# Start-up and last trips of a five-engine graph-attention pipeline: weight splitting interleaved with the first two batches, per-weight waits on the tensor engine, and the final score and bias work issued earlier

A Trainium2 kernel in raw Bass, reviewed for correctness before it was run.

## The reference

~~~python
import numpy as np
import jax
import jax.numpy as jnp
def _softmax(x, axis=-1):
    return jax.nn.softmax(x, axis=axis)
def _gelu(x):
    return jax.nn.gelu(x, approximate=True)
def _silu(x):
    return jax.nn.silu(x)
def _sigmoid(x):
    return jax.nn.sigmoid(x)
def _layernorm(x, axis=-1, eps=1e-05):
    m = jnp.mean(x, axis=axis, keepdims=True)
    v = jnp.var(x, axis=axis, keepdims=True)
    return (x - m) / jnp.sqrt(v + eps)
def _scatter_add(tgt, idx, src, axis=0):
    return tgt.at[idx].add(src)
def _segment_sum(src, seg, n):
    return jax.ops.segment_sum(src, seg, n)
kernel_name = 'mk_adj_preln_d1_adj_r2_38cd06'
def setup_inputs(seed: int=0):
    np.random.seed(seed)
    _w = jnp.asarray
    def _rec_inputs():
        import jax
        import jax.numpy as jnp
        _gk = jax.random.key(seed)
        x = 7.22e-05 + 1 * jax.random.normal(jax.random.fold_in(_gk, 1), (128, 128, 512), jnp.float32)
        _a = jax.random.bernoulli(jax.random.fold_in(_gk, 2), 0.03125, (128, 128, 128))
        _a = jnp.logical_or(_a, jnp.swapaxes(_a, -1, -2))
        _a = jnp.logical_or(_a, jnp.eye(128, dtype=bool))
        _af = _a.astype(jnp.float32)
        _af = _af * jax.random.uniform(jax.random.fold_in(_gk, 3), (128, 128, 128), jnp.float32, 0.05, 4.42607)
        adj = _af
        return (x, adj)
    x, adj = _rec_inputs()
    def _L0_gnn_setup():
        import jax, jax.numpy as jnp
        import numpy as np
        NUM_HEADS = 16
        key = jax.random.key(seed)
        ks = jax.random.split(key, 7)
        B, N, D = (16, 256, 512)
        return {'x': jax.random.normal(ks[0], (B, N, D), dtype=jnp.float32), 'spatial_encoding': jax.random.normal(ks[1], (B, N, N), dtype=jnp.float32), 'edge_encoding': jax.random.normal(ks[2], (B, N, N), dtype=jnp.float32), 'Wq': jax.random.normal(ks[3], (D, D), dtype=jnp.float32) * D ** (-0.5), 'Wk': jax.random.normal(ks[4], (D, D), dtype=jnp.float32) * D ** (-0.5), 'Wv': jax.random.normal(ks[5], (D, D), dtype=jnp.float32) * D ** (-0.5), 'Wo': jax.random.normal(ks[6], (D, D), dtype=jnp.float32) * D ** (-0.5)}
    _L0_gnn_all = _L0_gnn_setup()
    _L0_gnn_in = {k: v for k, v in _L0_gnn_all.items() if k in ('Wq', 'Wk', 'Wv', 'Wo')}
    del _L0_gnn_all
    return {'x': x, 'adj': adj, 'L0_gnn_Wq': _L0_gnn_in['Wq'], 'L0_gnn_Wk': _L0_gnn_in['Wk'], 'L0_gnn_Wv': _L0_gnn_in['Wv'], 'L0_gnn_Wo': _L0_gnn_in['Wo']}
def reference(x, adj, L0_gnn_Wq, L0_gnn_Wk, L0_gnn_Wv, L0_gnn_Wo):
    import jax
    import jax.numpy as jnp
    def _L0_gnn_ref(x, spatial_encoding, edge_encoding, Wq, Wk, Wv, Wo):
        import jax, jax.numpy as jnp
        import numpy as np
        NUM_HEADS = 16
        B, N, D = x.shape
        H = NUM_HEADS
        hd = D // H
        scale = D ** (-0.5)
        def split_heads(t):
            return t.reshape(B, N, H, hd).transpose(0, 2, 1, 3)
        q = split_heads(x @ Wq.T)
        k = split_heads(x @ Wk.T)
        v = split_heads(x @ Wv.T)
        bias = (spatial_encoding + edge_encoding)[:, None]
        a = jnp.einsum('bhnd,bhmd->bhnm', q, k) * scale + bias
        row_nonzero = jnp.any(a != 0, axis=-1, keepdims=True)
        a = jnp.where(row_nonzero, a, -jnp.inf)
        p = jax.nn.softmax(a, axis=-1)
        p = jnp.where(jnp.isnan(p), 0.0, p)
        o = jnp.einsum('bhnm,bhmd->bhnd', p, v)
        o = o.transpose(0, 2, 1, 3).reshape(B, N, D)
        return o @ Wo.T
    h = jnp.maximum(_layernorm(x, axis=-1), 0.0)
    x = x + _L0_gnn_ref(h, adj, adj, L0_gnn_Wq, L0_gnn_Wk, L0_gnn_Wv, L0_gnn_Wo)
    return x
_drawn_inputs = setup_inputs
def setup_inputs(seed=0):
    import zlib
    import numpy as np
    out = dict(_drawn_inputs(seed))
    spreads = {}
    factors = {'L0_gnn_Wq': 2.917, 'L0_gnn_Wk': 2.876}
    for name, (base, spread) in spreads.items():
        noise = np.random.default_rng([zlib.crc32(name.encode()), seed]).standard_normal(out[name].shape)
        drawn = base * np.exp(spread * noise) if base else spread * noise
        out[name] = jnp.asarray(drawn.astype(out[name].dtype))
    for name, factor in factors.items():
        out[name] = (out[name] * factor).astype(out[name].dtype)
    return out
~~~

## The kernel before

This version passed the check below.

~~~python
from contextlib import ExitStack
import concourse.bass as bass
from concourse import mybir
ALU = mybir.AluOpType
ACT = mybir.ActivationFunctionType
AX = mybir.AxisListType
F32 = mybir.dt.float32
F32R = mybir.dt.float32r
P = 128
HEADS = 16
BODY = 4
LEAD = 5
EPS = 1e-5
class Batch:
    def __init__(self, base, offset):
        self.base, self.offset = base, offset
        self.ahead, self.place = divmod(offset, BODY)
        self.group = base + self.ahead
    def __add__(self, k):
        return Batch(self.base, self.offset + k)
    def __sub__(self, k):
        return Batch(self.base, self.offset - k)
    def count(self, per_batch, more=0):
        return self.base * (BODY * per_batch) + (self.offset * per_batch + more)
    def within(self, n):
        return not isinstance(self.base, int) or 0 <= BODY * self.base + self.offset < n
    @property
    def parity(self):
        return self.place % 2
    @property
    def pair_parity(self):
        return self.place // 2
    @property
    def of_pair(self):
        return self - self.parity
    @property
    def of_group(self):
        return self - self.place
def preln_graph_attention(nc, x, adj, wqT, wkT, wvT, woT, out):
    B, N, D = x.shape
    assert N == P and D % P == 0 and B % BODY == 0
    HD = D // HEADS
    KC = D // P
    R = P // HD
    assert HEADS == R * KC
    SCALE = float(D) ** -0.5
    PAIR = 2 * N
    BLK = 32
    Q = N // BLK
    MOVES = [(i, j) for i in range(Q) for j in range(Q)]
    MOVED = 16 * len(MOVES)
    FIRST, LAST = 1, B // BODY - 2
    ctx = ExitStack()
    def sb(name, shape, dt=F32):
        return ctx.enter_context(nc.sbuf_tensor(name, shape, dt))
    def sem(name):
        return ctx.enter_context(nc.semaphore(name))
    x_of = x.rearrange("(g s) n d -> g s n d", s=BODY)
    adj_of = adj.rearrange("(g s) n m -> g s n m", s=BODY)
    out_of = out.rearrange("(g s) n d -> g s n d", s=BODY)
    with ctx:
        W_NAMES = ("q", "k", "v", "o")
        w_hi = [sb(f"w_hi_{n}", [P, KC, D], F32R) for n in W_NAMES]
        w_lo = [sb(f"w_lo_{n}", [P, KC, D], F32R) for n in W_NAMES]
        xs = sb("xs", [P, 2, BODY, D])
        adjs = sb("adjs", [P, BODY, N])
        adj2 = sb("adj2", [P, 2, N])
        stats = sb("stats", [P, 2, 6])
        moments = sb("moments", [P, 2, 2])
        rstd = sb("rstd", [P, 2, 2])
        hn = sb("hn", [P, 2, D])
        h_hi = [sb(f"h_hi{i}", [P, KC, PAIR], F32R) for i in range(2)]
        h_lo = [sb(f"h_lo{i}", [P, KC, PAIR], F32R) for i in range(2)]
        qk = sb("qk", [P, 2, KC, 2, PAIR])
        vs = sb("vs", [P, BODY, D])
        a = sb("a", [P, HEADS, N])
        pr = sb("pr", [P, HEADS, N])
        blocks = [sb(f"blocks{i}", [P, Q, HEADS, BLK]) for i in range(2)]
        prT = [sb(f"prT{i}", [P, Q, HEADS, BLK]) for i in range(2)]
        negmax = sb("negmax", [P, 2, HEADS])
        absmax = sb("absmax", [P, 2, HEADS])
        sums = sb("sums", [P, 2, HEADS])
        inv = sb("inv", [P, HEADS])
        inv_live = sb("inv_live", [P, 2, HEADS])
        o_hi = sb("o_hi", [P, KC, N], F32R)
        o_lo = sb("o_lo", [P, KC, N], F32R)
        y = sb("y", [P, 2, D])
        ident = sb("ident", [P, P])
        consts = sb("consts", [P, 2])
        stage = [pr[:].rearrange("p h n -> p (h n)"), a[:].rearrange("p h n -> p (h n)"),
                 blocks[0][:].rearrange("p j h n -> p (j h n)"), prT[0][:].rearrange("p i h n -> p (i h n)")]
        quad = [ctx.enter_context(nc.psum_tensor(f"quad{r}", [P, KC, N], F32)) for r in range(R)]
        bank_a = ctx.enter_context(nc.psum_tensor("bank_a", [P, D], F32))
        bank_b = ctx.enter_context(nc.psum_tensor("bank_b", [P, D], F32))
        bank_c = ctx.enter_context(nc.psum_tensor("bank_c", [P, D], F32))
        bank_o = ctx.enter_context(nc.psum_tensor("bank_o", [P, KC, N], F32))
        bank_t = bank_b[:].rearrange("p (c n) -> p c n", c=KC)
        w_in = [sem(f"w_in{i}") for i in range(4)]
        w_high = sem("w_high")
        w_low = sem("w_low")
        x_in = [sem(f"x_in{i}") for i in range(BODY)]
        adj_in = [sem(f"adj_in{i}") for i in range(BODY)]
        out_done = [sem(f"out_done{i}") for i in range(2)]
        ident_set = sem("ident_set")
        const_set = sem("const_set")
        scores_ready = sem("scores_ready")
        qk_ready = sem("qk_ready")
        v_ready = sem("v_ready")
        oT_ready = sem("oT_ready")
        rows_ready = sem("rows_ready")
        hT_ready = sem("hT_ready")
        qk_saved = sem("qk_saved")
        v_saved = sem("v_saved")
        oT_high = sem("oT_high")
        hT_high = sem("hT_high")
        exps = sem("exps")
        stats_done = sem("stats_done")
        moments_done = sem("moments_done")
        h_normed = sem("h_normed")
        biased = sem("biased")
        max_done = sem("max_done")
        abs_done = sem("abs_done")
        inv_done = sem("inv_done")
        inv_live_done = sem("inv_live_done")
        blocks_turned = sem("blocks_turned")
        oT_low = sem("oT_low")
        hT_low = sem("hT_low")
        y_done = sem("y_done")
        blocks_moved = [sem(f"blocks_moved{i}") for i in range(2)]
        adj_doubled = sem("adj_doubled")
        var_eps = sem("var_eps")
        rstd_done = sem("rstd_done")
        normed = sem("normed")
        block = ctx.enter_context(nc.Block())
        def x_ring(b, halves):
            return xs[:, halves[b.ahead % 2], b.place, :]
        def steps(eng, step, weight=None):
            for n in range(-LEAD, BODY * FIRST):
                if weight and n == 2 - LEAD:
                    weight(0)
                    weight(1)
                    weight(2)
                if weight and n == -1:
                    weight(3)
                step(Batch(0, n), (0, 1))
            with eng.Fori(FIRST, LAST, 1) as g:
                halves = (eng.snap(g % 2), eng.snap(1 - g % 2)) if step.__name__ == "step_x" else None
                for s in range(BODY):
                    step(Batch(g, s), halves)
            for n in range(BODY * LAST, B + 1):
                step(Batch(0, n), (0, 1))
        @block.sync
        def _(sp):
            def load_weight(i, src):
                sp.dma_start(stage[i].rearrange("p (c n) -> p c n", c=KC),
                             src.rearrange("(c p) n -> p c n", p=P)).then_inc(w_in[i], 16)
            def load_x(b, halves=(0, 1)):
                sp.dma_start(x_ring(b, halves), x_of[b.group, b.place]).then_inc(x_in[b.place], 16)
            def load_adj(b):
                sp.dma_start(adjs[:, b.place, :], adj_of[b.group, b.place]).then_inc(adj_in[b.place], 16)
            load_x(Batch(0, 0))
            load_x(Batch(0, 1))
            load_weight(0, wqT)
            load_weight(1, wkT)
            load_x(Batch(0, 2))
            load_x(Batch(0, 3))
            load_weight(2, wvT)
            for n in range(BODY):
                load_adj(Batch(0, n))
            load_weight(3, woT)
            for n in range(BODY, 2 * BODY):
                sp.wait_ge(stats_done, n - BODY + 1)
                load_x(Batch(0, n))
            for n in range(BODY, BODY + 2):
                sp.wait_ge(adj_doubled, n - BODY + 1)
                load_adj(Batch(0, n))
            def step_x(t, halves):
                if t.within(B):
                    sp.wait_ge(blocks_turned, t.count(2, 2))
                    if (t - 2).within(B):
                        sp.wait_ge(oT_ready, (t - 1).count(1))
                    for i, j in MOVES:
                        sp.dma_start(prT[t.parity][BLK * j:BLK * j + BLK, i, :, :],
                                     blocks[t.parity][BLK * i:BLK * i + BLK, j, :, :]
                                     ).then_inc(blocks_moved[t.parity], 16)
                u = t - 1
                if u.within(B):
                    sp.wait_ge(y_done, u.count(1, 1))
                    sp.dma_start(out_of[u.group, u.place], y[:, u.parity, :]).then_inc(out_done[u.parity], 16)
                    b = u + 2 * BODY
                    if b.within(B):
                        load_x(b, halves)
                b = t + (BODY + 2)
                if t.within(B) and b.within(B):
                    sp.wait_ge(adj_doubled, (b - BODY).count(1, 1))
                    load_adj(b)
            steps(sp, step_x)
            sp.wait_ge(out_done[0], 16 * (B // 2))
            sp.wait_ge(out_done[1], 16 * (B // 2))
        @block.tensor
        def _(pe):
            def product3(dst, hi_l, lo_l, hi_r, lo_r, chunks=range(KC)):
                for k in chunks:
                    pe.matmul(dst, hi_l(k), hi_r(k), start=(k == 0), stop=False)
                    pe.matmul(dst, hi_l(k), lo_r(k), start=False, stop=False)
                    last = pe.matmul(dst, lo_l(k), hi_r(k), start=False, stop=(k == KC - 1))
                return last
            def scores(b, chunks):
                if 0 in chunks:
                    pe.wait_ge(qk_saved, b.of_pair.count(2, 4))
                if 0 in chunks and (b - 1).within(B):
                    pe.wait_ge(biased, b.count(4))
                tok = slice(b.parity * N, b.parity * N + N)
                for c in chunks:
                    for r in range(R):
                        rows = slice(HD * r, HD * r + HD)
                        last = pe.matmul(quad[r][:, c, :], qk[rows, b.pair_parity, c, 0, tok],
                                         qk[rows, b.pair_parity, c, 1, tok], start=True, stop=True)
                if KC - 1 in chunks:
                    last.then_inc(scores_ready, 1)
            def qk_chunk(b, half, bank):
                c = 2 * b.parity + half
                hi, lo = h_hi[b.pair_parity], h_lo[b.pair_parity]
                cols = slice(P * c, P * c + P)
                for i in range(2):
                    last = product3(bank[:, i * PAIR:(i + 1) * PAIR],
                                    lambda k: w_hi[i][:, k, cols], lambda k: w_lo[i][:, k, cols],
                                    lambda k: hi[:, k, :], lambda k: lo[:, k, :])
                last.then_inc(qk_ready, 1)
            def step(t, _):
                b = t + 1
                if b.within(B):
                    scores(b, range(KC // 2))
                u = t - 1
                b = t + 3
                if b.within(B):
                    if not (b - 1).within(B):
                        pe.wait_ge(w_high, 3)
                        pe.wait_ge(w_low, 3)
                    pe.wait_ge(hT_low, b.of_pair.count(1, 2))
                    if (u - 1).within(B):
                        pe.wait_ge(y_done, u.count(1))
                    elif (b - 1).within(B):
                        pe.wait_ge(qk_saved, b.count(2, -1))
                    qk_chunk(b, 0, bank_a)
                if u.within(B):
                    pe.wait_ge(blocks_moved[u.parity], (u - u.parity).count(MOVED // 2, MOVED))
                    for c in range(KC):
                        for r in range(R):
                            f = P * c + HD * r
                            last = pe.matmul(bank_o[HD * r:HD * r + HD, c, :], vs[:, u.place, f:f + HD],
                                             prT[u.parity][:, :, KC * r + c, :], start=True, stop=True)
                    last.then_inc(oT_ready, 1)
                b = t + 1
                if b.within(B):
                    scores(b, range(KC // 2, KC))
                b = t + 3
                if b.within(B):
                    if (t + LEAD - 1).within(B):
                        pe.wait_ge(hT_low, t.count(1, LEAD))
                    elif (b - 1).within(B):
                        pe.wait_ge(qk_saved, b.count(2))
                    qk_chunk(b, 1, bank_b)
                if u.within(B):
                    if not (u - 1).within(B):
                        pe.wait_ge(w_high, 4)
                        pe.wait_ge(w_low, 4)
                    pe.wait_ge(oT_low, u.count(1, 1))
                    if (t + 3).within(B):
                        pe.wait_ge(qk_saved, (t + 3).count(2, 1))
                    else:
                        pe.wait_ge(y_done, u.count(1))
                    product3(bank_a[:], lambda k: o_hi[:, k, :], lambda k: o_lo[:, k, :],
                             lambda k: w_hi[3][:, k, :], lambda k: w_lo[3][:, k, :]).then_inc(rows_ready, 1)
                b = t + LEAD
                if b.within(B):
                    if not (b - 1).within(B):
                        pe.wait_ge(ident_set, 2)
                    pe.wait_ge(h_normed, b.count(1, 1))
                    if (t + 3).within(B):
                        pe.wait_ge(qk_saved, (t + 3).count(2, 2))
                    elif (b - 1).within(B):
                        pe.wait_ge(hT_low, b.count(1))
                    for k in range(KC):
                        last = pe.transpose(bank_t[:, k, :], hn[:, b.parity, P * k:P * k + P], ident[:])
                    last.then_inc(hT_ready, 1)
                b = t + 3
                if b.within(B):
                    if (b - 1).within(B):
                        pe.wait_ge(v_saved, b.count(1))
                    hi, lo = h_hi[b.pair_parity], h_lo[b.pair_parity]
                    tok = slice(b.parity * N, b.parity * N + N)
                    product3(bank_c[:], lambda k: hi[:, k, tok], lambda k: lo[:, k, tok],
                             lambda k: w_hi[2][:, k, :], lambda k: w_lo[2][:, k, :]).then_inc(v_ready, 1)
            steps(pe, step)
        @block.scalar
        def _(act):
            def exponentials(b, groups):
                for r in groups:
                    if r == 0 and not (b - 1).within(B):
                        act.wait_ge(w_low, len(W_NAMES))
                    if r == 0 and (b - 1).within(B):
                        act.wait_ge(blocks_turned, b.count(2))
                    if r % 2 == 0:
                        act.wait_ge(max_done, b.count(2, r // 2 + 1))
                    for c in range(KC):
                        i = KC * r + c
                        last = nc.scalar.activation(pr[:, i, :], a[:, i, :], ACT.Exp,
                                                    bias=negmax[:, b.parity, i:i + 1], scale=1.0,
                                                    accum_out=sums[:, b.parity, i:i + 1])
                    last.then_inc(exps, 1)
            def save_qk(b, half, bank):
                c = 2 * b.parity + half
                act.wait_ge(qk_ready, b.count(2, half + 1))
                nc.scalar.copy(qk[:, b.pair_parity, c, :, :].rearrange("p i n -> p (i n)"),
                               bank[:]).then_inc(qk_saved, 1)
            def high_weight(i):
                act.wait_ge(w_in[i], 16)
                nc.scalar.copy(w_hi[i][:].rearrange("p c n -> p (c n)"), stage[i]).then_inc(w_high, 1)
            def step(t, _):
                if t.within(B):
                    exponentials(t, (3,))
                b = t + 2
                if b.within(B):
                    act.wait_ge(v_ready, b.count(1, 1))
                    nc.scalar.copy(vs[:, b.place, :], bank_c[:]).then_inc(v_saved, 1)
                b = t + 3
                if b.within(B):
                    save_qk(b, 0, bank_a)
                u = t - 1
                if u.within(B):
                    act.wait_ge(oT_ready, u.count(1, 1))
                    nc.scalar.copy(o_hi[:], bank_o[:]).then_inc(oT_high, 1)
                b = t + 3
                if b.within(B):
                    save_qk(b, 1, bank_b)
                b = t + 1
                if b.within(B):
                    exponentials(b, (0, 1))
                b = t + LEAD
                if b.within(B):
                    act.wait_ge(hT_ready, b.count(1, 1))
                    tok = slice(b.parity * N, b.parity * N + N)
                    nc.scalar.activation(h_hi[b.pair_parity][:, :, tok], bank_t, ACT.Relu).then_inc(hT_high, 1)
                b = t + 1
                if b.within(B):
                    exponentials(b, (2,))
            steps(act, step, high_weight)
        @block.vector
        def _(dve):
            def low_weight(i):
                dve.wait_ge(w_high, i + 1)
                nc.vector.tensor_tensor(w_lo[i][:].rearrange("p c n -> p (c n)"), stage[i],
                                        w_hi[i][:].rearrange("p c n -> p (c n)").bitcast(F32),
                                        ALU.subtract).then_inc(w_low, 1)
            def reciprocals(b, part):
                cols = slice(part * HEADS // 2, (part + 1) * HEADS // 2)
                dve.wait_ge(exps, b.count(4, 2 * part + 2))
                nc.vector.reciprocal(inv[:, cols], sums[:, b.parity, cols]).then_inc(inv_done, 1)
            def live_rows_only(b, part):
                cols = slice(part * HEADS // 2, (part + 1) * HEADS // 2)
                dve.wait_ge(abs_done, b.count(2, part + 1))
                dve.wait_ge(inv_done, b.count(2, part + 1))
                nc.vector.scalar_tensor_tensor(out=inv_live[:, b.parity, cols], in0=absmax[:, b.parity, cols],
                                               scalar=0.0, in1=inv[:, cols], op0=ALU.not_equal,
                                               op1=ALU.mult).then_inc(inv_live_done, 1)
            def turn_blocks(b, part):
                heads = slice(part * HEADS // 2, (part + 1) * HEADS // 2)
                dve.wait_ge(normed, b.count(4, 2 * part + 2))
                if part == 0 and (b - 2).within(B):
                    dve.wait_ge(blocks_moved[b.parity], (b - 2 - b.parity).count(MOVED // 2, MOVED))
                nc.vector.transpose(blocks[b.parity][:, :, heads, :].rearrange("p j h q -> p h j q"),
                                    pr[:, heads, :].rearrange("p h (j m) -> p h j m", j=Q)).then_inc(blocks_turned, 1)
            def bias(b, groups):
                for r in groups:
                    nc.vector.scalar_tensor_tensor(
                        out=a[:, KC * r:KC * r + KC, :], in0=quad[r][:], scalar=SCALE,
                        in1=adj2[:, b.parity:b.parity + 1, :].to_broadcast([P, KC, N]),
                        op0=ALU.mult, op1=ALU.add).then_inc(biased, 1)
            def row_max(b, part):
                heads = slice(part * HEADS // 2, (part + 1) * HEADS // 2)
                dve.wait_ge(biased, b.count(4, 2 * part + 2))
                nc.vector.tensor_reduce(negmax[:, b.parity, heads], a[:, heads, :], AX.X, ALU.max,
                                        negate=True).then_inc(max_done, 1)
            def row_absmax(b, part):
                heads = slice(part * HEADS // 2, (part + 1) * HEADS // 2)
                nc.vector.tensor_reduce(absmax[:, b.parity, heads], a[:, heads, :], AX.X, ALU.max,
                                        apply_absolute_value=True).then_inc(abs_done, 1)
            def step_x(t, halves):
                b = t + LEAD
                if t.within(B):
                    turn_blocks(t, 0)
                if b.within(B):
                    dve.wait_ge(x_in[b.place], b.of_group.count(4, 16))
                if t.within(B):
                    reciprocals(t, 1)
                if b.within(B):
                    nc.vector.bn_stats(stats[:, b.parity, :], x_ring(b, halves)).then_inc(stats_done, 1)
                    dve.wait_ge(stats_done, b.count(1, 1))
                if t.within(B):
                    live_rows_only(t, 1)
                if b.within(B):
                    nc.vector.bn_aggr(moments[:, b.parity, :], stats[:, b.parity, :]).then_inc(moments_done, 1)
                if t.within(B):
                    turn_blocks(t, 1)
                if b.within(B):
                    dve.wait_ge(rstd_done, b.count(1, 1))
                    if (b - 2).within(B):
                        dve.wait_ge(hT_ready, (b - 2).count(1, 1))
                    nc.vector.tensor_scalar(hn[:, b.parity, :], x_ring(b, halves), moments[:, b.parity, 0:1],
                                            rstd[:, b.parity, 1:2], ALU.subtract, ALU.mult).then_inc(h_normed, 1)
                u = t - 1
                if u.within(B):
                    dve.wait_ge(oT_high, u.count(1, 1))
                    nc.vector.tensor_tensor(o_lo[:], bank_o[:], o_hi[:].bitcast(F32), ALU.subtract).then_inc(oT_low, 1)
                b = t + 1
                if b.within(B):
                    dve.wait_ge(scores_ready, b.count(1, 1))
                    dve.wait_ge(adj_doubled, b.count(1, 1))
                    if (b - 1).within(B):
                        dve.wait_ge(exps, b.count(4))
                    bias(b, (0, 1))
                    row_max(b, 0)
                    bias(b, (2, 3))
                    row_max(b, 1)
                    row_absmax(b, 0)
                    reciprocals(b, 0)
                    live_rows_only(b, 0)
                    row_absmax(b, 1)
                if u.within(B):
                    dve.wait_ge(rows_ready, u.count(1, 1))
                    if (u - 2).within(B):
                        dve.wait_ge(out_done[u.parity], (u - 2 - u.parity).count(8, 16))
                    nc.vector.tensor_tensor(y[:, u.parity, :], bank_a[:], x_ring(u, halves), ALU.add).then_inc(y_done, 1)
                b = t + LEAD
                if b.within(B):
                    dve.wait_ge(hT_high, b.count(1, 1))
                    tok = slice(b.parity * N, b.parity * N + N)
                    nc.vector.scalar_tensor_tensor(out=h_lo[b.pair_parity][:, :, tok], in0=bank_t, scalar=0.0,
                                                   in1=h_hi[b.pair_parity][:, :, tok].bitcast(F32),
                                                   op0=ALU.max, op1=ALU.subtract).then_inc(hT_low, 1)
            steps(dve, step_x, low_weight)
        @block.gpsimd
        def _(pool):
            nc.gpsimd.memset(ident[:], 0.0).then_inc(ident_set, 1)
            pool.wait_ge(ident_set, 1)
            nc.gpsimd.affine_select(out=ident[:], in_=ident[:], compare_op=ALU.not_equal, fill=1.0, base=0,
                                    pattern=[[-1, P]], channel_multiplier=1).then_inc(ident_set, 1)
            nc.gpsimd.memset(consts[:, 0:1], EPS).then_inc(const_set, 1)
            nc.gpsimd.memset(consts[:, 1:2], -0.5).then_inc(const_set, 1)
            pool.wait_ge(const_set, 2)
            def double_adj(b):
                pool.wait_ge(adj_in[b.place], b.of_group.count(4, 16))
                if (b - 2).within(B):
                    pool.wait_ge(biased, (b - 2).count(4, 4))
                nc.gpsimd.tensor_tensor(adj2[:, b.parity, :], adjs[:, b.place, :], adjs[:, b.place, :],
                                        ALU.add).then_inc(adj_doubled, 1)
            def normalise(b, groups):
                for r in groups:
                    if r % 2 == 0:
                        pool.wait_ge(inv_live_done, b.count(2, r // 2 + 1))
                    heads = slice(KC * r, KC * r + KC)
                    nc.gpsimd.tensor_tensor(pr[:, heads, :], pr[:, heads, :],
                                            inv_live[:, b.parity, heads].unsqueeze(2).to_broadcast([P, KC, N]),
                                            ALU.mult).then_inc(normed, 1)
            def step(t, _):
                if t.within(B):
                    normalise(t, (2, 3))
                b = t + LEAD
                if b.within(B):
                    pool.wait_ge(moments_done, b.count(1, 1))
                    nc.gpsimd.tensor_tensor(rstd[:, b.parity, 0:1], moments[:, b.parity, 1:2], consts[:, 0:1],
                                            ALU.add).then_inc(var_eps, 1)
                    pool.wait_ge(var_eps, b.count(1, 1))
                    nc.gpsimd.tensor_tensor(rstd[:, b.parity, 1:2], rstd[:, b.parity, 0:1], consts[:, 1:2],
                                            ALU.pow).then_inc(rstd_done, 1)
                b = t + 2
                if b.within(B):
                    double_adj(b)
                b = t + 1
                if b.within(B):
                    normalise(b, (0, 1))
            steps(pool, step)
_INS = ["x", "adj", "L0_gnn_Wq", "L0_gnn_Wk", "L0_gnn_Wv", "L0_gnn_Wo"]
def kernel(**inputs):
    import numpy as np
    import concourse.bacc as bacc
    from concourse.bass_utils import run_bass_kernel_spmd
    nc = bacc.Bacc("TRN2", target_bir_lowering=False, num_devices=1)
    arrays, args = {}, []
    for name in _INS:
        a = np.asarray(inputs[name])
        a = np.ascontiguousarray(a.T if a.ndim == 2 else a)
        arrays[f"in_{name}"] = a
        args.append(nc.dram_tensor(f"in_{name}", a.shape, mybir.dt.from_np(a.dtype), kind="ExternalInput").ap())
    shape = inputs["x"].shape
    args.append(nc.dram_tensor("out_0", shape, F32, kind="ExternalOutput").ap())
    preln_graph_attention(nc, *args)
    r = run_bass_kernel_spmd(nc, [arrays], core_ids=[0])
    return r.results[0]["out_0"]
~~~

## The change

The change shortens the pipeline's fill and drain. At the start, the ScalarE and VectorE streams interleave the high/low weight split with the first two batches' normalisation and transposed-activation split, and TensorE waits for each weight only where it is first used. At the end, where no Q/K products remain to interleave, TensorE issues all score chunks of the next batch at the head of the step, and VectorE biases and maximises the first half of the heads before turning the second half of the current batch. The steady-state order is meant to stay as it was, with repeated code moved into helpers.

~~~diff
--- before.py
+++ after.py
@@ -133,19 +133,15 @@
         normed = sem("normed")
         block = ctx.enter_context(nc.Block())
         def x_ring(b, halves):
             return xs[:, halves[b.ahead % 2], b.place, :]
-        def steps(eng, step, weight=None):
-            for n in range(-LEAD, BODY * FIRST):
-                if weight and n == 2 - LEAD:
-                    weight(0)
-                    weight(1)
-                    weight(2)
-                if weight and n == -1:
-                    weight(3)
+        def steps(eng, step, first=-LEAD, output_weight=None, uses_x_ring=False):
+            for n in range(first, BODY * FIRST):
+                if output_weight and n == -1:
+                    output_weight(3)
                 step(Batch(0, n), (0, 1))
             with eng.Fori(FIRST, LAST, 1) as g:
-                halves = (eng.snap(g % 2), eng.snap(1 - g % 2)) if step.__name__ == "step_x" else None
+                halves = (eng.snap(g % 2), eng.snap(1 - g % 2)) if uses_x_ring else None
                 for s in range(BODY):
                     step(Batch(g, s), halves)
             for n in range(BODY * LAST, B + 1):
                 step(Batch(0, n), (0, 1))
@@ -173,9 +169,9 @@
                 load_x(Batch(0, n))
             for n in range(BODY, BODY + 2):
                 sp.wait_ge(adj_doubled, n - BODY + 1)
                 load_adj(Batch(0, n))
-            def step_x(t, halves):
+            def step(t, halves):
                 if t.within(B):
                     sp.wait_ge(blocks_turned, t.count(2, 2))
                     if (t - 2).within(B):
                         sp.wait_ge(oT_ready, (t - 1).count(1))
@@ -193,9 +189,9 @@
                 b = t + (BODY + 2)
                 if t.within(B) and b.within(B):
                     sp.wait_ge(adj_doubled, (b - BODY).count(1, 1))
                     load_adj(b)
-            steps(sp, step_x)
+            steps(sp, step, uses_x_ring=True)
             sp.wait_ge(out_done[0], 16 * (B // 2))
             sp.wait_ge(out_done[1], 16 * (B // 2))
         @block.tensor
         def _(pe):
@@ -222,22 +218,21 @@
                 c = 2 * b.parity + half
                 hi, lo = h_hi[b.pair_parity], h_lo[b.pair_parity]
                 cols = slice(P * c, P * c + P)
                 for i in range(2):
+                    if half == 0 and not (b - 1).within(B):
+                        pe.wait_ge(w_low, i + 1)
                     last = product3(bank[:, i * PAIR:(i + 1) * PAIR],
                                     lambda k: w_hi[i][:, k, cols], lambda k: w_lo[i][:, k, cols],
                                     lambda k: hi[:, k, :], lambda k: lo[:, k, :])
                 last.then_inc(qk_ready, 1)
             def step(t, _):
                 b = t + 1
                 if b.within(B):
-                    scores(b, range(KC // 2))
+                    scores(b, range(KC // 2) if (t + 3).within(B) else range(KC))
                 u = t - 1
                 b = t + 3
                 if b.within(B):
-                    if not (b - 1).within(B):
-                        pe.wait_ge(w_high, 3)
-                        pe.wait_ge(w_low, 3)
                     pe.wait_ge(hT_low, b.of_pair.count(1, 2))
                     if (u - 1).within(B):
                         pe.wait_ge(y_done, u.count(1))
                     elif (b - 1).within(B):
@@ -251,9 +246,9 @@
                             last = pe.matmul(bank_o[HD * r:HD * r + HD, c, :], vs[:, u.place, f:f + HD],
                                              prT[u.parity][:, :, KC * r + c, :], start=True, stop=True)
                     last.then_inc(oT_ready, 1)
                 b = t + 1
-                if b.within(B):
+                if b.within(B) and (t + 3).within(B):
                     scores(b, range(KC // 2, KC))
                 b = t + 3
                 if b.within(B):
                     if (t + LEAD - 1).within(B):
@@ -262,9 +257,8 @@
                         pe.wait_ge(qk_saved, b.count(2))
                     qk_chunk(b, 1, bank_b)
                 if u.within(B):
                     if not (u - 1).within(B):
-                        pe.wait_ge(w_high, 4)
                         pe.wait_ge(w_low, 4)
                     pe.wait_ge(oT_low, u.count(1, 1))
                     if (t + 3).within(B):
                         pe.wait_ge(qk_saved, (t + 3).count(2, 1))
@@ -287,8 +281,10 @@
                 b = t + 3
                 if b.within(B):
                     if (b - 1).within(B):
                         pe.wait_ge(v_saved, b.count(1))
+                    else:
+                        pe.wait_ge(w_low, 3)
                     hi, lo = h_hi[b.pair_parity], h_lo[b.pair_parity]
                     tok = slice(b.parity * N, b.parity * N + N)
                     product3(bank_c[:], lambda k: hi[:, k, tok], lambda k: lo[:, k, tok],
                              lambda k: w_hi[2][:, k, :], lambda k: w_lo[2][:, k, :]).then_inc(v_ready, 1)
@@ -313,8 +309,12 @@
                 c = 2 * b.parity + half
                 act.wait_ge(qk_ready, b.count(2, half + 1))
                 nc.scalar.copy(qk[:, b.pair_parity, c, :, :].rearrange("p i n -> p (i n)"),
                                bank[:]).then_inc(qk_saved, 1)
+            def high_hT(b):
+                act.wait_ge(hT_ready, b.count(1, 1))
+                tok = slice(b.parity * N, b.parity * N + N)
+                nc.scalar.activation(h_hi[b.pair_parity][:, :, tok], bank_t, ACT.Relu).then_inc(hT_high, 1)
             def high_weight(i):
                 act.wait_ge(w_in[i], 16)
                 nc.scalar.copy(w_hi[i][:].rearrange("p c n -> p (c n)"), stage[i]).then_inc(w_high, 1)
             def step(t, _):
@@ -336,24 +336,42 @@
                     save_qk(b, 1, bank_b)
                 b = t + 1
                 if b.within(B):
                     exponentials(b, (0, 1))
-                b = t + LEAD
-                if b.within(B):
-                    act.wait_ge(hT_ready, b.count(1, 1))
-                    tok = slice(b.parity * N, b.parity * N + N)
-                    nc.scalar.activation(h_hi[b.pair_parity][:, :, tok], bank_t, ACT.Relu).then_inc(hT_high, 1)
+                if (t + LEAD).within(B):
+                    high_hT(t + LEAD)
                 b = t + 1
                 if b.within(B):
                     exponentials(b, (2,))
-            steps(act, step, high_weight)
+            high_hT(Batch(0, 0))
+            high_weight(0)
+            high_hT(Batch(0, 1))
+            high_weight(1)
+            high_weight(2)
+            steps(act, step, first=2 - LEAD, output_weight=high_weight)
         @block.vector
         def _(dve):
             def low_weight(i):
                 dve.wait_ge(w_high, i + 1)
                 nc.vector.tensor_tensor(w_lo[i][:].rearrange("p c n -> p (c n)"), stage[i],
                                         w_hi[i][:].rearrange("p c n -> p (c n)").bitcast(F32),
                                         ALU.subtract).then_inc(w_low, 1)
+            def statistics(b, halves):
+                nc.vector.bn_stats(stats[:, b.parity, :], x_ring(b, halves)).then_inc(stats_done, 1)
+            def aggregate(b):
+                nc.vector.bn_aggr(moments[:, b.parity, :], stats[:, b.parity, :]).then_inc(moments_done, 1)
+            def norm_rows(b, halves):
+                dve.wait_ge(rstd_done, b.count(1, 1))
+                if (b - 2).within(B):
+                    dve.wait_ge(hT_ready, (b - 2).count(1, 1))
+                nc.vector.tensor_scalar(hn[:, b.parity, :], x_ring(b, halves), moments[:, b.parity, 0:1],
+                                        rstd[:, b.parity, 1:2], ALU.subtract, ALU.mult).then_inc(h_normed, 1)
+            def low_hT(b):
+                dve.wait_ge(hT_high, b.count(1, 1))
+                tok = slice(b.parity * N, b.parity * N + N)
+                nc.vector.scalar_tensor_tensor(out=h_lo[b.pair_parity][:, :, tok], in0=bank_t, scalar=0.0,
+                                               in1=h_hi[b.pair_parity][:, :, tok].bitcast(F32),
+                                               op0=ALU.max, op1=ALU.subtract).then_inc(hT_low, 1)
             def reciprocals(b, part):
                 cols = slice(part * HEADS // 2, (part + 1) * HEADS // 2)
                 dve.wait_ge(exps, b.count(4, 2 * part + 2))
                 nc.vector.reciprocal(inv[:, cols], sums[:, b.parity, cols]).then_inc(inv_done, 1)
@@ -370,60 +388,60 @@
                 if part == 0 and (b - 2).within(B):
                     dve.wait_ge(blocks_moved[b.parity], (b - 2 - b.parity).count(MOVED // 2, MOVED))
                 nc.vector.transpose(blocks[b.parity][:, :, heads, :].rearrange("p j h q -> p h j q"),
                                     pr[:, heads, :].rearrange("p h (j m) -> p h j m", j=Q)).then_inc(blocks_turned, 1)
-            def bias(b, groups):
-                for r in groups:
+            def biased_max(b, part):
+                if part == 0:
+                    dve.wait_ge(scores_ready, b.count(1, 1))
+                    dve.wait_ge(adj_doubled, b.count(1, 1))
+                    if (b - 1).within(B):
+                        dve.wait_ge(exps, b.count(4))
+                for r in (2 * part, 2 * part + 1):
                     nc.vector.scalar_tensor_tensor(
                         out=a[:, KC * r:KC * r + KC, :], in0=quad[r][:], scalar=SCALE,
                         in1=adj2[:, b.parity:b.parity + 1, :].to_broadcast([P, KC, N]),
                         op0=ALU.mult, op1=ALU.add).then_inc(biased, 1)
-            def row_max(b, part):
                 heads = slice(part * HEADS // 2, (part + 1) * HEADS // 2)
                 dve.wait_ge(biased, b.count(4, 2 * part + 2))
                 nc.vector.tensor_reduce(negmax[:, b.parity, heads], a[:, heads, :], AX.X, ALU.max,
                                         negate=True).then_inc(max_done, 1)
             def row_absmax(b, part):
                 heads = slice(part * HEADS // 2, (part + 1) * HEADS // 2)
                 nc.vector.tensor_reduce(absmax[:, b.parity, heads], a[:, heads, :], AX.X, ALU.max,
                                         apply_absolute_value=True).then_inc(abs_done, 1)
-            def step_x(t, halves):
+            def step(t, halves):
                 b = t + LEAD
                 if t.within(B):
                     turn_blocks(t, 0)
                 if b.within(B):
                     dve.wait_ge(x_in[b.place], b.of_group.count(4, 16))
                 if t.within(B):
                     reciprocals(t, 1)
                 if b.within(B):
-                    nc.vector.bn_stats(stats[:, b.parity, :], x_ring(b, halves)).then_inc(stats_done, 1)
+                    statistics(b, halves)
                     dve.wait_ge(stats_done, b.count(1, 1))
                 if t.within(B):
                     live_rows_only(t, 1)
                 if b.within(B):
-                    nc.vector.bn_aggr(moments[:, b.parity, :], stats[:, b.parity, :]).then_inc(moments_done, 1)
+                    aggregate(b)
+                early = not (t + 3).within(B)
+                b = t + 1
+                if b.within(B) and early:
+                    biased_max(b, 0)
                 if t.within(B):
                     turn_blocks(t, 1)
-                if b.within(B):
-                    dve.wait_ge(rstd_done, b.count(1, 1))
-                    if (b - 2).within(B):
-                        dve.wait_ge(hT_ready, (b - 2).count(1, 1))
-                    nc.vector.tensor_scalar(hn[:, b.parity, :], x_ring(b, halves), moments[:, b.parity, 0:1],
-                                            rstd[:, b.parity, 1:2], ALU.subtract, ALU.mult).then_inc(h_normed, 1)
+                b = t + LEAD
+                if b.within(B):
+                    norm_rows(b, halves)
                 u = t - 1
                 if u.within(B):
                     dve.wait_ge(oT_high, u.count(1, 1))
                     nc.vector.tensor_tensor(o_lo[:], bank_o[:], o_hi[:].bitcast(F32), ALU.subtract).then_inc(oT_low, 1)
                 b = t + 1
                 if b.within(B):
-                    dve.wait_ge(scores_ready, b.count(1, 1))
-                    dve.wait_ge(adj_doubled, b.count(1, 1))
-                    if (b - 1).within(B):
-                        dve.wait_ge(exps, b.count(4))
-                    bias(b, (0, 1))
-                    row_max(b, 0)
-                    bias(b, (2, 3))
-                    row_max(b, 1)
+                    if not early:
+                        biased_max(b, 0)
+                    biased_max(b, 1)
                     row_absmax(b, 0)
                     reciprocals(b, 0)
                     live_rows_only(b, 0)
                     row_absmax(b, 1)
@@ -431,16 +449,24 @@
                     dve.wait_ge(rows_ready, u.count(1, 1))
                     if (u - 2).within(B):
                         dve.wait_ge(out_done[u.parity], (u - 2 - u.parity).count(8, 16))
                     nc.vector.tensor_tensor(y[:, u.parity, :], bank_a[:], x_ring(u, halves), ALU.add).then_inc(y_done, 1)
-                b = t + LEAD
-                if b.within(B):
-                    dve.wait_ge(hT_high, b.count(1, 1))
-                    tok = slice(b.parity * N, b.parity * N + N)
-                    nc.vector.scalar_tensor_tensor(out=h_lo[b.pair_parity][:, :, tok], in0=bank_t, scalar=0.0,
-                                                   in1=h_hi[b.pair_parity][:, :, tok].bitcast(F32),
-                                                   op0=ALU.max, op1=ALU.subtract).then_inc(hT_low, 1)
-            steps(dve, step_x, low_weight)
+                if (t + LEAD).within(B):
+                    low_hT(t + LEAD)
+            first, second = Batch(0, 0), Batch(0, 1)
+            for b in (first, second):
+                dve.wait_ge(x_in[b.place], 16)
+                statistics(b, (0, 1))
+                dve.wait_ge(stats_done, b.count(1, 1))
+                aggregate(b)
+            norm_rows(first, (0, 1))
+            norm_rows(second, (0, 1))
+            low_hT(first)
+            low_weight(0)
+            low_hT(second)
+            low_weight(1)
+            low_weight(2)
+            steps(dve, step, first=2 - LEAD, output_weight=low_weight, uses_x_ring=True)
         @block.gpsimd
         def _(pool):
             nc.gpsimd.memset(ident[:], 0.0).then_inc(ident_set, 1)
             pool.wait_ge(ident_set, 1)
~~~

## The check

The check is the build for the chip, then a run in the instruction-level simulator with its race detector on. The run must end, and the outputs must be finite and agree with the reference within bounds. The ways it can end:

A. it passes
B. a data race: two accesses to the same memory (SBUF, PSUM or DRAM) that nothing orders, a PSUM bank conflict among them
C. a semaphore race: a wait that different increments can meet, or an increment or clear that is not ordered with a wait and can change what the wait sees
D. deadlock or hang: instructions wait on each other for ever, whether the build finds the cycle, the simulator stops, or the run times out
E. NaN or inf turns up in an output or on the way
F. wrong values: finite, but they differ from the reference by more than the check allows
G. a read of memory that was never written or still holds another tile's data, or an access out of bounds
H. the build refuses the kernel: no space, an operand or instruction that the hardware rules do not allow, or a check of the builder such as low-precision accumulation
I. the chip stops the program with an error

## The review, before the run

The two regions that moved are the start (trips -5 to -3) and the tail (t = 125 and 126). The loop body should be unchanged. There `base` is not an int, so `within` is always true, `early` is false, the scores stay split in two halves and no weight wait is emitted.

**Start, deadlock.**
- VectorE runs stats and aggregate for batches 0 and 1, norm 0, norm 1, low_hT(0), low_weight(0), low_hT(1), low_weight(1), low_weight(2).
- ScalarE runs high_hT(0), weight 0, high_hT(1), weights 1 and 2. TensorE and Pool still start at -5.
- TensorE's transpose of batch 0 needs `h_normed` 1. Its transpose of batch 1 needs `h_normed` 2 and `hT_low` 1.
- `hT_low` 1 comes from low_hT(0), which precedes any weight work on VectorE and needs only `hT_high` 1.
- low_weight(0) needs `w_high` 1, which ScalarE gives after `w_in[0]`. low_hT(1) needs `hT_high` 2, after transpose 1. There is no cycle.
- Pool's `rstd` for batches 0 and 1 waits on `moments_done` 1 and 2, both raised before norm 0.

**Start, data.**
- `bank_t` is reused for batch 1 only after `hT_low` ≥ 1. ScalarE's read is covered through `hT_high`.
- `stats`, `moments`, `rstd` and `hn` each have two parity slots, so batches 0 and 1 do not collide. Batch 2 comes after low_hT(1), which implies both norms are finished.
- The RAW from `bn_stats` to `bn_aggr` keeps its `stats_done` wait. `x_in[place]` ≥ 16 equals the old count, and reloads of that semaphore still follow `stats_done`.

**Weights.**
- `qk_chunk` half 0 waits `w_low` ≥ 1 before the Q product and ≥ 2 before the K product. Half 1 follows in program order. V waits ≥ 3 and the output product ≥ 4.
- low_weight(i) itself waits `w_high` ≥ i+1, so `w_low` also covers `w_hi`. Dropping the direct `w_high` waits is safe.
- Staging buffers: `pr` is guarded by the wait for `w_low` 4. `a` and `blocks[0]` are written later on VectorE itself. `prT[0]` is written only after `blocks_turned`.

**Tail, TensorE.**
- At t=125, scores(126) waits `qk_saved` ≥ 256, which ScalarE reaches in step 124 with batch 127. It also waits `biased` ≥ 504, all of batch 125.
- At t=126 the waits are 256 and 508. Chunk 3 is included, so `scores_ready` is raised once per batch, and the second call is skipped under the complementary condition.
- `scores_ready` no longer implies that the value product of batch t-1 is done. `prT` reuse waits `oT_ready`, `vs` reuse waits `v_ready`, and `bank_o` follows the earlier `oT_low` wait. No reader needed the lost order.

**Tail, VectorE.** This is the place that deserves the least trust.
- At t=125, `biased_max(126, 0)` waits `scores_ready` 127, `adj_doubled` 127 and `exps` 504.
- `exps` 504 means batch 125 has finished with every head of `a`. `row_absmax` of batch 125 is covered by the earlier `abs_done` wait.
- The scores come at the head of TensorE step 125, which needs only VectorE step 124. `adj_doubled` 127 comes from Pool step 124. `exps` 504 is already required by `reciprocals(t, 1)`. No cycle forms.
- At t=126, `adj_doubled` 128 is Pool step 125, whose `inv_live_done` 252 is raised before the early block.
- `max_done` now rises before `turn_blocks(t, 1)`, so ScalarE could try to overwrite `pr` early. `act.wait_ge(blocks_turned, b.count(2))` needs 252 for batch 126, so both halves of batch 125 must be turned first.
- Part 1 inherits the part 0 waits and sits before `row_absmax`. TensorE and Pool wait for all four `biased` counts, so the earlier first two release nothing.
- At t=127, `early` is true but batch 128 is outside the range.

**Python and numerics.** `uses_x_ring=True` is passed for sync and vector, the only users of `halves`. Weight 3 still fires at n = -1 on both engines. Shapes, dtypes, tiles and arithmetic are the same.

A 92%, B 3%, C 1%, D 2%, E 0.3%, F 0.7%, G 0.3%, H 0.5%, I 0.2%.

Forecast: A

## The result

The version passed the check.

## Why

No earlier try and no run with a part left out is shown. The pass rules out a race, hang or wrong result in this simulation. Which wait carries the weight is read from the code, and every slip below is not run.

**Fill, order of the streams.** VectorE normalises batches 0 and 1, then runs `low_hT(first)`, `low_weight(0)`, `low_hT(second)`, `low_weight(1)`. ScalarE runs `high_hT` of batch 0, weight 0, `high_hT` of batch 1, weight 1. TensorE's transpose of batch 1 waits for `hT_low` ≥ 1, which `low_hT(first)` gives before any weight wait, so the chain runs forward.

A small slip closes it: put `low_weight(1)` ahead of `low_hT(first)` on VectorE. `low_weight(1)` waits for `w_high` ≥ 2. ScalarE raises that only after `high_hT` of batch 1, which waits for `hT_ready` ≥ 2. TensorE's second transpose waits for `hT_low` ≥ 1, still behind `low_weight(1)`. That is a deadlock.

**Fill, trip numbers.** ScalarE and VectorE now start at `first=2 - LEAD`, trip -3, because trips -5 and -4 are written out by hand. Had one kept the default start, it would have processed batches 0 and 1 twice, and `hT_high` or `hT_low` would have run two counts ahead.

**Weights.** TensorE takes `pe.wait_ge(w_low, i + 1)` before the Q and K products, 3 before V and 4 before the output product. `low_weight(i)` itself waits for `w_high` ≥ i + 1, so `w_low` covers both halves of the split and the removed `w_high` waits added nothing. A wait of `i` in place of `i + 1` would let the K product read `w_hi[1]` and `w_lo[1]` unordered with their writes.

**Tail, scores.** `early` and the full `range(KC)` hold for trips 125 and 126; at 127 the next batch is out of range. The second call carries `b.within(B) and (t + 3).within(B)`, the exact complement, so `scores_ready` rises once per batch. Without that guard chunks 2 and 3 would be written again after `scores_ready` had released VectorE, racing with the reads of the quads in `biased_max`.

**Tail, bias before the second turn.** At trip 125 part 0 writes half of `a` after `exps` ≥ 504, when ScalarE has finished batch 125. `live_rows_only(t, 1)` has already waited for `abs_done` ≥ 252.

The earlier `max_done` does not free `pr` too soon, since ScalarE also runs `act.wait_ge(blocks_turned, b.count(2))`, which is 252 for batch 126: both halves turned. A count one lower would cover only the first half, heads 0 to 7; for heads 8 to 15 the order would then rest on `max_done` ≥ 254 coming after `turn_blocks(t, 1)` in VectorE's program order.

At trip 126 `adj_doubled` ≥ 128 comes from Pool's trip 125. Its opening wait, `inv_live_done` ≥ 252, was met in VectorE's trip 125.

**Loop.** `within` returns true for a symbolic base, so the body keeps its old order.

The evidence does not settle whether fill and drain became shorter. No timing is shown.

## On a chip

The ScalarE skill page measures errors of up to 165 ULP for `Exp` on silicon, and nothing shown says how the simulator rounds it or the float32r products, so the margin on a chip is open. Nothing shown measures time on a chip either, so the gain the change aims at is also open.

## The review in hindsight

The forecast was right. The deciding steps were following the hand-ordered start through VectorE, ScalarE and TensorE until the `hT_low` ≥ 1 edge was seen to precede all weight work on VectorE, and putting numbers on the tail: 504 for `exps`, 252 for `blocks_turned`, 128 for `adj_doubled`. The check that ScalarE needs both halves turned answered the question raised by the earlier `max_done`.

One reason was brief. For the staging buffers it says "`a` and `blocks[0]` are written later on VectorE itself". The hazard there is a write after a read. The VectorE skill page's warning about program order concerns a read after a write. The code gives an order through semaphores: `w_low` ≥ 2 gates the K product, then `qk_ready`, `qk_saved` and `scores_ready` lead to the first bias write of `a`. `blocks[0]` is first written after `normed`, which follows exponentials that waited for `w_low` 4. The conclusion stands.

## What to carry to other kernels

When a prologue is unrolled by hand on some engines only, check that each engine's loop starts after exactly the trips written out, and walk the cross-engine waits in the new order of every stream for a cycle. When work moves earlier, list what its semaphores used to imply and find another wait for each reader and each buffer reuse; here `blocks_turned` and `oT_ready` carried that. When a wait is dropped as covered, show the chain that covers it, as `w_low` does for `w_high`.
